# A change to a kernel

A Trainium2 kernel in raw Bass. Each change is traced through the code before it is run; then its result is given, and at the end why.

## The inputs

From the reference program:

~~~python
kernel_name = 'mk_seq_postln_d2_jaxref_r8_9ca7a5'
~~~

The reference program's inputs, by name, type and shape:

~~~text
L0_attn_x: float32 [8, 512, 128]
L0_attn_w_qkv: float32 [384, 128]
L0_attn_w_out: float32 [128, 128]
L0_attn_gamma: float32 [128]
L0_attn_beta: float32 [128]
L0_ffn_keys: float32 [16, 128]
L0_ffn_w1: float32 [16, 512, 128]
L0_ffn_b1: float32 [16, 512]
L0_ffn_w2: float32 [16, 128, 512]
L0_ffn_b2: float32 [16, 128]
L0_ffn_rw: float32 [16, 128]
L0_ffn_rb: float32 [16]
L1_attn_W_write: float32 [128, 128]
L1_attn_W_read: float32 [128, 128]
L1_attn_decay: float32 []
L1_attn_log_alpha: float32 []
L1_ffn_Wr: float32 [128, 8]
L1_ffn_Wg: float32 [8, 128, 512]
L1_ffn_Wu: float32 [8, 128, 512]
L1_ffn_Wd: float32 [8, 512, 128]
~~~

## The kernel

This version passes the check below. Parts that the changes do not touch are left out, as marked.

~~~python
from contextlib import ExitStack
import concourse.bass as bass
from concourse import mybir
F32 = mybir.dt.float32
BF16 = mybir.dt.bfloat16
U32 = mybir.dt.uint32
I32 = mybir.dt.int32
ALU = mybir.AluOpType
ACT = mybir.ActivationFunctionType
AX = mybir.AxisListType.X
P = 128
D = 128
B, L = 8, 512
T = L // P
NT = B * T
H, HD = 16, 8
HALF = 16
G = 4
# ... lines 19 to 22 left out
VG = 4 * HD
# ... lines 24 to 26 left out
QB, KB = 32, 64
# ... lines 28 to 35 left out
REGION = B * L + TILE
# ... lines 37 to 41 left out
XW = 2 * D + 2
RING = 4
W1_AT, W2_AT = 0, E0 * HID
WG_AT = 0
WU_AT = E1 * HID
WD_AT = 2 * E1 * HID
# ... lines 48 to 54 stand in the diff
C_EVEN = C_CAUSAL + L
C_COLS = C_EVEN + 1
CB_IDENT, CB_TRI, CB_ONES, CB_BAND, CB_SEL = 0, 128, 256, 384, 896
CB_COLS = CB_SEL + H * P
def max_tiles(experts, k):
    n = (B * L * k + experts * (TILE - 1)) // TILE
    return -(-n // RING) * RING
TILES = max_tiles(E0, K0)
FIN = 4
LOOK = 2
class Chain:
    def __init__(self, eng, sem, base=0):
        self.eng, self.sem, self.base, self.n = eng, sem, base, 0
    def link(self, ins):
        ins.then_inc(self.sem, 1)
        self.n += 1
        self.eng.wait_ge(self.sem, self.base + self.n)
        return ins
# ... lines 73 to 78 left out
def bc(ap, axis, n):
    ap = ap.unsqueeze(axis)
    shape = list(ap.shape)
    shape[axis] = n
    return ap.to_broadcast(shape)
def program(nc, x_in, w_all, wq_s, wk_s, wv_t, wo_t, gamma, beta, keys_t, rw_t, rb, b1, b2,
            w_write, w_read_t, decay, log_alpha, wr, const, const_b, out):
    ctx = ExitStack()
    with ctx:
        scope = ctx
        def sb(name, shape, dt=F32):
            return scope.enter_context(nc.sbuf_tensor(name, shape, dt))
        def pb(name):
            return ctx.enter_context(nc.psum_tensor(name, [P, 512], F32))
        def sem(name):
            return ctx.enter_context(nc.semaphore(name))
# ... lines 95 to 101 stand in the diff
        ident_b = cb[:, CB_IDENT:CB_IDENT + P]
        tri = cb[:, CB_TRI:CB_TRI + P]
# ... lines 104 to 106 left out
        row_no = cf[:, C_ROW:C_ROW + 1]
        steps = cf[:, C_STEP:C_STEP + E0]
        nmat = cf[:, C_NMAT:C_NMAT + L]
        even = cf[:, C_EVEN:C_EVEN + 1]
        causal = cf[:, C_CAUSAL:C_CAUSAL + L]
# ... lines 112 to 173 left out
        wqs = sb("wqs", [P, 512])
        wks = sb("wks", [P, 512])
# ... lines 176 to 178 left out
        mv = sb("mv", [P, T, 2])
        ve = sb("ve", [P, T])
# ... lines 181 to 187 stand in the diff
        one_of = sb("one_of", [P, G * 5 * HD])
        nm = sb("nm", [P, 2, H])
# ... lines 190 to 193 left out
        prob = sb("prob", [P, G, 4 * P])
        rden = sb("rden", [P, P])
        ao_t = sb("ao_t", [P, 2, L])
# ... lines 197 to 221 left out
        pm = [sb(f"pm{e}", [P, L - e * P]) for e in range(T)]
# ... lines 223 to 234 left out
        proj = [pb("proj0"), pb("proj1")]
        xbank = pb("xbank")
        num_ps, den_ps = avbank[:, 0:P], avbank[:, 384:512]
        lg_ps = proj[1][:, 0:T * E0].rearrange("p (t e) -> p t e", t=T)
        last_rk_ps = proj[1][:, P:P + T * E0].rearrange("p (t e) -> p t e", t=T)
# ... lines 240 to 243 left out
        h_bank, y_bank = s_bank + t_bank, [avbank, proj[0]]
        v_bank, ws_bank, r_bank = avbank, t_bank + s_bank, proj[0]
        x1_ts = [x1_t, x1_tl[:, :]]
        tiles = [max_tiles(E0, K0), max_tiles(E1, K1)]
        experts = [E0, E1]
        top = [K0, K1]
# ... lines 250 to 256 stand in the diff
         y2_ready, var3_ready, rstd3_ready, x2_ready, x2_turned, x2_copied, vv_ready, vv_copied,
         ws_ready, decayed, reads_ready, y3_ready, comb_done, out_ready, yf_ready, dlog_ready, x1_spread,
# ... lines 259 to 265 stand in the diff
                "y2_ready var3_ready rstd3_ready x2_ready x2_turned x2_copied vv_ready vv_copied "
                "ws_ready decayed reads_ready y3_ready comb_done out_ready yf_ready dlog_ready x1_spread "
# ... lines 268 to 286 left out
        x_tiles = x_in.rearrange("b (t p) d -> p (b t) d", p=P)
        def value_at(par, w):
# ... lines 289 to 294 stand in the diff
        def experts_of(eng, n, first, count):
            which = {nc.tensor: mybir.EngineType.PE, nc.scalar: mybir.EngineType.Activation}[eng]
# ... lines 297 to 313 left out
        def over_attention(eng, body, ch=None, steps=0):
# ... lines 315 to 327 left out
        LOADS, LOADS_ACT, LOADS_LATER = 13, 4, 5
# ... lines 329 to 333 left out
        def _(sp):
            for dst, src in [(xres[:, 0:T, :], x_tiles[:, 0:T, :]), (cf[:, 0:C_NMAT], const[:, 0:C_NMAT]),
# ... lines 336 to 342 left out
                sp.dma_start(dst, src).then_inc(loaded, 16)
            for dst, src in [(xres[:, T:NT, :], x_tiles[:, T:NT, :]), (wo[:, :], wo_t), (b1_sb[:, :], b1),
                             (wr_sb[:, :], wr), (cf[:, C_NMAT:C_COLS], const[:, C_NMAT:C_COLS])]:
                sp.dma_start(dst, src).then_inc(loaded_later, 16)
            half = H // 2
            band_of = const_b[:, CB_BAND:CB_BAND + P]
            far, near = band_of[2 * QB:3 * QB, 0:HALF], band_of[QB:2 * QB, HALF:HALF + KB]
            for j in range(P // QB):
                rows = slice(QB * j, QB * j + QB)
                whole = [k for k in range(3) if (j, k) not in ((0, 0), (P // QB - 1, 2))]
                sp.dma_start(mask_s[rows, whole[0]:whole[-1] + 1, :], bc(near, 1, len(whole))).then_inc(masks_in, 16)
            last = slice(P - QB, P)
            for dst, src in [(mask_s[0:QB, 0, 0:HALF], far), (mask_s[0:QB, 0, HALF:KB], near[:, HALF:KB]),
                             (mask_s[last, 2, KB - HALF:KB], far), (mask_s[last, 2, 0:KB - HALF], near[:, 0:KB - HALF])]:
                sp.dma_start(dst, src).then_inc(masks_in, 16)
# ... lines 358 to 364 left out
            sp.dma_start(mov[H:P, :, :], bc(const_b[0:P - H, CB_IDENT:CB_IDENT + MQ], 1, 2)).then_inc(masks_in, 16)
# ... lines 366 to 380 left out
            def expert_tiles(n):
# ... lines 382 to 403 left out
                def group(g):
                    first = type(g) is int and g == 0
                    second = type(g) is int and g == 1
                    rows = rows_of(0, RING) if first else rows_of(RING * g - RING, 2 * RING)
# ... lines 408 to 416 left out
                rows = rows_of(RING * more, RING)
                for u in range(RING):
                    numbers_of(rows[u], u, None if u < 2 else RING * more + u - 1, more)
            def load_outputs(n, b):
                dst, at = (gat0, gat1)[n], b % (2, FIN)[n]
# ... lines 422 to 450 left out
        def _(pool):
            def rows_from(n):
                k_n = top[n]
                for par in range(2):
                    ins = pool.iota(x1p[:, par, :, 0:k_n, 2 * D:XW].bitcast(I32), [[P * k_n, T], [1, k_n]],
                                    base=(par - 2) * L * k_n, channel_multiplier=k_n)
                return ins
            for edge in (slice(0, HALF), slice(HALF + L, 2 * HALF + L)):
                pool.memset(kst[:, :, :, edge], 0.0)
            pool.memset(one_of[:, :].rearrange("p (g x) -> p g x", g=G)[:, :, HD:5 * HD], 0.0)
            for n in range(2):
# ... lines 462 to 472 stand in the diff
                pool.tensor_tensor(rstd[:, :], ve[:, :], nhalf, ALU.pow).then_inc(rstd_ready, 1)
            def body(b, i, par, prev, nxt, nxt2):
                for w in range(NW):
                    for g in range(G):
# ... lines 477 to 488 left out
                    if w < CPB_0:
                        pool.wait_ge(hi_done, CPB_0 * b + w + 1)
                        at = (b * CPB_0 + w) * CH
                        pool.tensor_tensor(w0_lo[:, bass.ds(at, CH)], w_raw[:, w % 2, :],
                                           w0_hi[:, bass.ds(at, CH)], ALU.subtract).then_inc(lo_done, 1)
            def paced_scatter(par, w, g, win):
                pool.wait_ge(exp_done, G * win + g + 1)
# ... lines 496 to 506 left out
            def low_rows(n, b, par):
                pool.wait_ge(x1_high, B * n + b + 1)
                pool.tensor_tensor(x1p[:, par, :, 0, D:2 * D], x1f[:, :, :],
                                   x1p[:, par, :, 0, 0:D], ALU.subtract).then_inc(x1_low, 1)
# ... lines 511 to 519 left out
            def low_weights(b, i, par, k):
                c = CPB_1 * b + k
                pool.wait_ge(hi_done, CHUNKS_0 + c + 1)
                pool.tensor_tensor(w1_lo[:, bass.ds(c * CH, CH)], w_raw[:, (par * CPB_1 + k) % 2, :],
                                   w1_hi[:, bass.ds(c * CH, CH)], ALU.subtract).then_inc(lo_done, 1)
# ... lines 525 to 541 left out
            def final_scales(b):
# ... lines 543 to 548 left out
                pool.tensor_tensor(shift[:, :], minus_mean[:, :], rstd2[:, :], ALU.mult).then_inc(scaled, 1)
# ... lines 550 to 590 left out
        def _(dve):
# ... lines 592 to 595 left out
            dve.tensor_tensor(keys2[:, :], keys_sb[:, 0, :], keys_sb[:, 0, :], ALU.mult).then_inc(keys_ready, 1)
            dve.scalar_tensor_tensor(out=g_route[:, :], in0=keys_sb[:, 0, :], scalar=2.0, in1=keys_sb[:, 1, :],
                                     op0=ALU.mult, op1=ALU.add)
            dve.wait_ge(routes_ready, 1)
            ch.link(dve.tensor_tensor(c_route[:, :], rb_sb[:, :], rt_lg[:, 0, :], ALU.subtract))
            dve.tensor_reduce(fours[:, :], ident[:, RING:P].rearrange("p (a b) -> p a b", b=RING)[:, :, 0], AX.X, ALU.add)
            dve.tensor_copy(b2t[0:E0, :], b2_raw[0:E0, :])
            ch.link(dve.tensor_copy(b2_hi[32:32 + E0, :], b2_raw[32:32 + E0, :]))
            ch.link(dve.tensor_tensor(b2t[32:32 + E0, :], b2_raw[32:32 + E0, :], b2_hi[32:32 + E0, :], ALU.subtract))
            def stats(src, st, m, v, ready):
                for t in range(T):
                    ins = dve.bn_stats(st[:, t, :], src(t))
                ch.link(ins)
# ... lines 609 to 611 left out
                ch.link(ins)
                dve.tensor_scalar(v[:, :], m[:, :, 1], EPS, None, ALU.add).then_inc(ready, 1)
            def prep_stats(b):
                stats(lambda t: xres[:, b * T + t, :], stat, mv, ve, var_ready)
            def prep_xhat(b):
                dve.wait_ge(rstd_ready, b + 1)
                dve.wait_ge(xhat_turned, b)
                for t in range(T):
# ... lines 620 to 631 stand in the diff
                                  AX.X, ALU.max, negate=True).then_inc(max_done, 1)
            def split_max(b, phase):
                dve.wait_ge(max_done, 2 * G * b + G * phase + G)
# ... lines 635 to 637 left out
                ch.link(dve.tensor_copy(nmx[:, phase, :, :, 0:H // 2], nm_of))
                dve.tensor_tensor(nmx[:, phase, :, :, H // 2:H], nm_of, nmx[:, phase, :, :, 0:H // 2],
                                  ALU.subtract).then_inc(nm_split, 1)
            def divide(win, w, par, beside=None):
# ... lines 642 to 645 left out
                ch.link(dve.reciprocal(rden[:, 0:NQ[w]], den_ps[:, 0:NQ[w]]))
                dve.tensor_tensor(ao_t[:, par, lo:hi], num_ps[:, 0:NQ[w]], rden[:, 0:NQ[w]], ALU.mult).then_inc(ao_ready, 1)
            def take_logits(n, b):
                dve.wait_ge(lg_ready[n], b + 1)
                if n == 0:
                    dve.tensor_tensor(lg[:, :, :], lg_ps, bc(c_route[:, :], 1, T), ALU.add).then_inc(logits_taken, 1)
                    dve.wait_ge(logits_taken, b + 1)
                else:
                    ch.link(dve.tensor_copy(lg[:, :, 0:E1], rt_lg[:, :, 0:E1]))
            def choose(n):
# ... lines 656 to 665 left out
                dve.tensor_tensor(dtop[:, :, 0:k_n], mx8[:, :, 0:k_n], mx8[:, :, 0:1].to_broadcast([P, T, k_n]),
                                  ALU.subtract).then_inc(d_ready[n], 1)
                ch.link(dve.tensor_copy(idf[:, :, 0:k_n], ix8[:, :, 0:k_n]))
            def mark(n):
# ... lines 670 to 673 left out
                with nc.allow_low_precision(reason="the sums are 0 or 1"):
                    dve.tensor_reduce(mk, oh.rearrange("p t k e -> p t e k"), AX.X, ALU.add).then_inc(mask_ready[n], 1)
            def take_ranks(n, b, ranks):
                e_n = experts[n]
                dve.wait_ge(rank_ready[n], b + 1)
                dve.tensor_tensor(r2[:, :, 0:e_n], ranks[:, :, 0:e_n], bc(base_e[:, 0:e_n], 1, T),
                                  ALU.add).then_inc(rank_used[n], 1)
# ... lines 681 to 700 left out
            def next_rows(n, par):
                rows = x1p[:, par, :, 0:top[n], 2 * D:XW].bitcast(I32)
                dve.tensor_scalar(rows, rows, 2 * L * top[n], None, ALU.add)
            def tile_table(n):
# ... lines 705 to 707 left out
                dve.tensor_tensor(tails[0:1, 0:e_n], cnt[0:1, 0:e_n], base_e[0:1, 0:e_n], ALU.add).then_inc(tails_ready[n], 1)
# ... lines 709 to 723 left out
                dve.scalar_tensor_tensor(out=tile_e[:, 5:6], in0=tile_e[:, 2:3], scalar=tile_e[:, 3:4],
                                         in1=cnt[:, 0:1], op0=ALU.mult, op1=ALU.add).then_inc(table_ready[n], 1)
# ... lines 726 to 729 left out
            def expert_tiles(n):
                def group(g):
                    ch = Chain(dve, tile_step[n], 2 * RING * g)
                    for u in range(RING):
# ... lines 734 to 740 left out
                        if n == 0:
                            for half in range(2):
                                c = slice(2 * half, 2 * half + 2)
                                dve.wait_ge(act_done[n], 2 * j + half + 1)
                                ch.link(dve.tensor_copy(h_hi[:, par, c, :], act_out[:, par, c, :]))
                                dve.tensor_tensor(h_lo[:, par, c, :], act_out[:, par, c, :], h_hi[:, par, c, :],
                                                  ALU.subtract).then_inc(split_done[n], 1)
                        else:
                            for c in range(NC_H):
                                dve.wait_ge(act_done[n], NC_H * j + c + 1)
                                dve.tensor_tensor(hid[:, par, c, :], act_out[:, par, c, :], h_bank[c][:, TILE:2 * TILE],
                                                  ALU.mult).then_inc(gated, 1)
                            for half in range(2):
                                c = slice(2 * half, 2 * half + 2)
                                dve.wait_ge(gated_high, 2 * j + half + 1)
                                dve.tensor_tensor(h_lo[:, par, c, :], hid[:, par, c, :], h_hi[:, par, c, :],
                                                  ALU.subtract).then_inc(split_done[n], 1)
# ... lines 758 to 787 left out
            def decay_of(b, e):
                dve.wait_ge(ws_ready, T * b + e + 1)
                dve.tensor_tensor(pm[e][:, :], ws_bank[e][:, 0:L - e * P],
                                  decay_m[:, 0:L - e * P], ALU.mult).then_inc(decayed, 1)
            def linear_body(b, i, par, prev, nxt, nxt2):
                dve.wait_ge(reads_ready, b + 1)
                dve.scalar_tensor_tensor(out=y3[:, :, :].rearrange("p t d -> p (t d)"),
                                         in0=x2w[:, :, :].rearrange("p t d -> p (t d)"), scalar=2.0,
                                         in1=r_bank[:, :], op0=ALU.mult, op1=ALU.add).then_inc(y3_ready, 1)
# ... lines 797 to 829 left out
            def final_sums(b):
# ... lines 831 to 834 left out
                for k in range(K1):
                    for t in range(T):
                        before = xres[:, b * T + t, :] if k == 0 else yf[:, par, t, :]
                        ins = dve.scalar_tensor_tensor(out=yf[:, par, t, :], in0=gat1[:, b % FIN, t, k, :],
                                                       scalar=wres[:, b * T + t, k:k + 1], in1=before,
                                                       op0=ALU.mult, op1=ALU.add)
                    if k < K1 - 1:
                        ch.link(ins)
# ... lines 843 to 847 left out
            def residual(b):
                dve.wait_ge(o_ready, b + 1)
                dve.scalar_tensor_tensor(out=y[:, :, :].rearrange("p t d -> p (t d)"),
                                         in0=xres[:, bass.ds(b * T, T), :].rearrange("p t d -> p (t d)"), scalar=2.0,
                                         in1=proj[0][:, :], op0=ALU.mult, op1=ALU.add).then_inc(y_ready, 1)
# ... lines 853 to 855 left out
            def normalise(b, i, par, kept=True):
                if kept:
                    dve.wait_ge(x1_kept, b)
                dve.wait_ge(scattered[par], 16 * T * K0 * i)
# ... lines 860 to 869 stand in the diff
                        beside = None
# ... lines 871 to 873 left out
                    if w < 2:
# ... lines 875 to 881 stand in the diff
                    if w == 1:
# ... lines 883 to 902 stand in the diff
                            take_logits(0, b - 1)
# ... lines 904 to 906 left out
                    if w == 4 and nxt:
                        for g in range(G):
# ... lines 909 to 913 left out
                    if w == 4 and not nxt:
                        weigh(0, b - 1)
                        take_ranks(0, b - 1, last_rk_ps)
# ... lines 917 to 929 stand in the diff
            max_of(0, 0, 3)
# ... lines 931 to 953 left out
            dve.tensor_tensor(decay_m[:, :], decay_m[:, :], causal, ALU.mult).then_inc(decay_ready, 1)
# ... lines 955 to 970 left out
        def _(act):
            for dst, src in [(wqs[:, :], wq_s), (wks[:, :], wk_s), (cb[:, :], const_b), (wv[:, :], wv_t)]:
                act.dma_start(dst, src).then_inc(loaded_act, 16)
            act.wait_ge(loaded, 16 * LOADS)
            def prep(b):
# ... lines 976 to 984 stand in the diff
                    ins = nc.scalar.copy(value_at(par, w),
                                         proj[1][:, w * P:w * P + P].rearrange("p (t g d) -> p t g d", t=4, g=G))
                ins.then_inc(v_copied, 1)
                act.wait_ge(v_ready, 2 * b + 2)
                nc.scalar.copy(value_at(par, 4),
                               proj[0][:, 0:P].rearrange("p (t g d) -> p t g d", t=4, g=G)).then_inc(v_copied, 1)
            def lay_max(win, w):
                act.wait_ge(nm_ready, win + 1)
                nc.scalar.copy(mov[0:H, :, 0:NQ[w]], nm_ps[:, :, 0:NQ[w]]).then_inc(nm_laid, 1)
            def probs(win, w, g):
                act.wait_ge(st_ready, G * win + g + 1)
# ... lines 996 to 998 left out
            def high_rows(n, b, i, par):
                act.wait_ge(x1_ready, B * n + b + 1)
                act.wait_ge((scattered, scattered1)[n][par], 16 * T * top[n] * i)
                nc.scalar.copy(x1p[:, par, :, 0, 0:D], x1f[:, :, :]).then_inc(x1_high, 1)
            def spread(n, b, par):
                act.wait_ge(x1_low, B * n + b + 1)
                for t in range(T):
                    ins = nc.scalar.copy(x1p[:, par, t, 1:top[n], 0:2 * D].bitcast(F32),
                                         bc(x1p[:, par, t, 0, 0:2 * D].bitcast(F32), 1, top[n] - 1))
                ins.then_inc(x1_spread, 1)
            def keep(b):
                nc.scalar.copy(xres[:, bass.ds(b * T, T), :], x1f[:, :, :]).then_inc(x1_kept, 1)
            def copy_x1(b, bank):
# ... lines 1012 to 1021 stand in the diff
                    probs(win, w, 1)
# ... lines 1023 to 1029 stand in the diff
                    if w == 4 and not nxt:
                        route(0, b - 1)
                        spread(0, b - 1, 1 - par)
                    probs(win, w, 2)
                    probs(win, w, 3)
                    if w == 4 and nxt:
# ... lines 1036 to 1062 stand in the diff
                                       w_raw[:, w % 2, :]).then_inc(hi_done, 1)
                    if w == 4 and not nxt:
# ... lines 1065 to 1068 left out
            def expert_tiles(n):
                def take_out(j, u, use):
# ... lines 1071 to 1073 left out
                    nc.scalar.copy(ysb[:, u, :, :], y_bank[u % 2][:, 0:S2 * D].rearrange("p (s d) -> p s d", s=S2)
                                   ).then_inc(y_done[n], 1)
                def group(g):
                    es = experts_of(act, n, RING * g, RING) if n == 0 else None
                    for u in range(RING):
# ... lines 1079 to 1090 left out
                        else:
# ... lines 1092 to 1099 left out
                            for half in range(2):
                                c = slice(2 * half, 2 * half + 2)
                                act.wait_ge(gated, NC_H * j + 2 * half + 2)
                                nc.scalar.copy(h_hi[:, par, c, :], hid[:, par, c, :]).then_inc(gated_high, 1)
# ... lines 1104 to 1108 left out
            def keep_x2_turned(b):
                act.wait_ge(x2_turned, b + 1)
                nc.scalar.copy(x2_t[:, 1:L + 1], proj[1][:, :]).then_inc(x2_copied, 1)
            def keep_values(b):
                act.wait_ge(vv_ready, b + 1)
                nc.scalar.copy(vv[:, :, :].rearrange("p t d -> p (t d)"), v_bank[:, :]).then_inc(vv_copied, 1)
            def linear_body(b, i, par, nxt, nxt2):
                def high_weights(k):
                    at = par * CPB_1 + k
                    act.wait_ge(raw_in[at % 2], 16 * (CHUNKS_0 // 2 + CPB_1 * i + at // 2 + 1))
                    nc.scalar.copy(w1_hi[:, bass.ds((CPB_1 * b + k) * CH, CH)],
# ... lines 1120 to 1123 left out
                nc.scalar.copy(x1_tl[:, :], xbank[:, :]).then_inc(x1_copied, 1)
# ... lines 1125 to 1137 left out
            nc.scalar.activation(dlog[:, :], dexp[:, :], ACT.Ln, bias=1.0).then_inc(dlog_ready, 1)
            act.wait_ge(wc_ready, 1)
# ... lines 1140 to 1147 stand in the diff
            over_attention(act, body)
            high_rows(0, B - 1, B // 2 - 1, 1)
            copy_x1(B - 1, proj[0])
# ... lines 1151 to 1154 left out
            act.wait_ge(loaded_later, 16 * LOADS_LATER)
# ... lines 1156 to 1171 left out
        def _(pe):
# ... lines 1173 to 1177 left out
            def turn(b):
                pe.wait_ge(xhat_ready, b + 1)
# ... lines 1180 to 1197 stand in the diff
                for g in gs:
                    at = 2 * G * b + G * phase + g
                    if not (type(at) is int and at < 2):
                        pe.wait_ge(max_done, at - 1)
                    pe.matmul(s_bank[g % 2][:, :].rearrange("p (s t k) -> p s t k", s=2, t=4), ident_b,
                              bc(mask_s[:, phase:phase + 2, :], 2, 4), start=True, stop=True)
                for s in range(2):
                    for t in range(4):
                        for j in range(P // QB):
                            q = (2 * phase + s) * P + QB * j
                            for g in gs:
                                rows, at = slice(32 * g, 32 * g + 32), 4 * KB * s + KB * t
                                ins = pe.matmul(s_bank[g % 2][QB * j:QB * j + QB, at:at + KB], qst[rows, par, t, q:q + QB],
                                                kst[rows, par, t, q:q + KB], start=False, stop=True,
                                                skip_group_check=True, tile_position=(32 * g, QB * j))
                                if (s, t, j) == (1, 3, P // QB - 1):
                                    ins.then_inc(s_ready, 1)
            def turn_max(b, w):
# ... lines 1216 to 1219 left out
                for s in range(lo // P, (hi - 1) // P + 1):
                    q0, q1 = max(lo, P * s), min(hi, P * s + P)
                    for half in range(2):
                        ins = pe.matmul(nm_ps[:, half, q0 - lo:q1 - lo], nmx[:, s // 2, s % 2, half, :],
                                        ident_b[:, q0 - P * s:q1 - P * s], start=first, stop=True, skip_group_check=True)
                        first = False
                ins.then_inc(nm_ready, 1)
            def scores_t(win, w, par, gs):
                nq, lo = NQ[w], QLO[w]
                banks = [t_bank[g % 2][:, 0:4 * nq].rearrange("p (t q) -> p t q", t=4) for g in gs]
                for g in gs:
                    if g >= 2 or not (type(win) is int and win == 0):
                        pe.wait_ge(exp_done, G * win + g - 1)
                for t in range(4):
                    for g, bank in zip(gs, banks):
                        rows = slice(32 * g, 32 * g + 32)
# ... lines 1236 to 1239 left out
                for g, bank in zip(gs, banks):
                    for t in range(4):
                        c = 4 * g + t
                        ins = pe.matmul(bank[:, t, :], lay[:, (lo - WIN[w]) // HALF, c % (H // 2), :],
                                        mov[:, c // (H // 2), 0:nq], start=False, stop=True, skip_group_check=True)
                    ins.then_inc(st_ready, 1)
            def weighted(win, w, par, g):
                if g == 0 and not (w == 0 and type(win) is int and win == 0):
                    pe.wait_ge(ao_ready, win)
                pe.wait_ge(exp_done, G * win + g + 1)
                nq = NQ[w]
                ones = one_of[:, 4 * HD * g:4 * HD * g + 4 * HD]
                for dst in (num_ps, den_ps):
                    for t in range(4):
                        ins = pe.matmul(dst[32 * t:32 * t + 32, 0:nq],
                                        value_block(par, w, t, g) if dst is num_ps else ones,
                                        prob[:, g, t * nq:(t + 1) * nq],
                                        start=g == 0 and dst is num_ps, stop=True,
                                        skip_group_check=True, tile_position=(0, 32 * t))
                if g == G - 1:
                    ins.then_inc(av_ready, 1)
            def project_out(b, par):
                pe.wait_ge(ao_ready, NW * (b + 1))
                for t in range(T):
                    ins = pe.matmul(proj[0][:, t * P:(t + 1) * P], ao_t[:, par, t * P:(t + 1) * P], wo[:, :],
                                    start=True, stop=True)
# ... lines 1266 to 1274 stand in the diff
                    scores_t(win, w, par, (0, 1))
# ... lines 1276 to 1282 stand in the diff
                        weighted(win - 1, (w - 1) % NW, par if w > 0 else 1 - par, 3)
                    if w == 0:
                        if prev == 2:
                            ranks(0, b - 2, rk_ps)
                        if nxt:
                            pe.wait_ge(v_copied, 2 * (b + 1))
# ... lines 1289 to 1305 stand in the diff
                        if prev:
                            pe.wait_ge(logits_taken, b)
# ... lines 1308 to 1321 stand in the diff
                        ranks(0, b - 1, last_rk_ps)
                    if w < NW - 1:
# ... lines 1324 to 1337 stand in the diff
                    ins = pe.transpose(bank[:, t * P:(t + 1) * P], x1f[:, t, :], ident)
                ins.then_inc(x1_turned, 1)
            def logits(n, b, dst):
                pe.wait_ge(x1_copied, B * n + b + 1)
                for t in range(T):
                    ins = pe.matmul(dst[:, t, 0:experts[n]], x1_ts[n][:, t * P:(t + 1) * P], (g_route, wr_sb)[n][:, :],
                                    start=True, stop=True)
                ins.then_inc(lg_ready[n], 1)
            def ranks(n, b, dst):
# ... lines 1347 to 1350 left out
                dst, mk = dst[:, :, 0:e_n], mask[:, :, 0:e_n]
                pe.matmul(dst, tri, mk, start=True, stop=True)
                for t in range(T - 1):
                    pe.matmul(dst[:, t + 1:T, :], ones_b, bc(mk[:, t, :], 1, T - 1 - t), start=False,
                              stop=True, skip_group_check=True)
                pe.matmul(dst, ones_b, bc(carry_b[n][:, :], 1, T), start=False, stop=True,
                          skip_group_check=True).then_inc(rank_ready[n], 1)
            def tile_table(n):
# ... lines 1359 to 1362 left out
                for c in range(2):
                    pe.transpose(xbank[0:1, c * P:(c + 1) * P], tile_e[:, 4 + c:5 + c], ident)
# ... lines 1365 to 1367 left out
            def expert_tiles(n):
# ... lines 1369 to 1374 left out
                def outputs(j, u, e, last):
# ... lines 1376 to 1382 left out
                    for half in range(2):
                        pe.wait_ge(split_done[n], 2 * j + half + 1)
                        for k in range(S2):
                            dst, rows = y_bank[par][:, k * D:(k + 1) * D], slice(k * P, (k + 1) * P)
# ... lines 1387 to 1456 left out
                ranks(1, b, rank_ps)
# ... lines 1458 to 1465 stand in the diff
                scores(0, 0, 0, gs)
            pe.wait_ge(loaded_later, 16 * LOADS_LATER)
# ... lines 1468 to 1473 left out
            turn_x1(0, B - 1, proj[0])
# ... lines 1475 to 1486 left out
def constants():
    import numpy as np
    row = np.arange(P)
    cf = np.zeros((P, C_COLS), np.float32)
    cf[:, C_IDENT:C_IDENT + P] = np.eye(P)
    part = row % 32 // HD
# ... lines 1493 to 1513 left out
def kernel(**inputs):
# ... lines 1515 to 1527 left out
    cf, cb = constants()
# ... lines 1529 to 1557 left out
~~~

## The check

Each version is built for the chip and then run in the instruction-level simulator with its race detector on. The run must end, and the outputs must be finite and agree with the reference within bounds. A version can fail by a data race, a semaphore race, a deadlock, NaN or inf, wrong values, a read of memory that it has not written, or a refusal by the build. The simulator fills memory that was never written with NaN and refuses most reads of bytes that still belong to an earlier tile. The race detector takes semaphore waits and drains, with what follows from them, as order. Queue order serves between TensorE's matmuls and transposes, except in the row-tile case below; on another engine it does not order a compute instruction's write after an earlier compute instruction's read, whatever the distance. It also counts as data races, when nothing orders them, two engines on one PSUM bank and 32-partition quadrant, reads included; two matmuls from different row tiles of one tiling mode into one bank and quadrant; and two Pool instructions in which different Q7 cores both read or both write the same 16 partitions, the cores being counted from each operand's start partition. A wait on an engine's compute instruction covers its earlier compute instructions. Most reads of SBUF or PSUM bytes last written under another tensor's name are refused, padding included.

## Change 1, to the kernel above

~~~diff
--- before.py
+++ after.py
@@ -48,7 +48,7 @@
 SCALE = float(HD) ** -0.5
 DEPTH_SCALE = 12.0 ** -0.5
 DVE_STEPS = 21
-STACK_BANK = [1, 1, 1, 0, 1, 0, 1, 0]
+STACK_BANK = [1, 0] * 4
 DVE_STEPS_1 = 20
 C_IDENT, C_NEG, C_IOTA, C_BASE, C_NHALF, C_ROW, C_STEP = 0, 128, 130, 146, 162, 166, 167
 C_NMAT, C_CAUSAL = 183, 183 + L
@@ -95,7 +95,6 @@
         cf = sb("cf", [P, C_COLS])
         cb = sb("cb", [P, CB_COLS], BF16)
         ident = cf[:, C_IDENT:C_IDENT + P]
-        neg_low = cf[:, C_NEG:C_NEG + 2]
         iota_e = cf[:, C_IOTA:C_IOTA + E0]
         base_e = cf[:, C_BASE:C_BASE + E0]
         nhalf = cf[:, C_NHALF:C_NHALF + T]
@@ -181,7 +180,10 @@
         rstd = sb("rstd", [P, T])
         xh = sb("xh", [P, T, D])
         xn_t = sb("xn_t", [P, L])
-        hi16 = sb("hi16", [P, 2, L], BF16)
+        w_once = sb("w_once", [P, 2, P])
+        qk_half = sb("qk_half", [P, 2, 2, L], BF16)
+        rows_of_head = sb("rows_of_head", [P, 4 * HD])
+        spread_of = sb("spread_of", [P, 2, 2, G, 4, HD], BF16)
         qst = sb("qst", [P, 2, G, L], BF16)
         kst = sb("kst", [P, 2, G, L + 2 * HALF], BF16)
         vf = sb("vf", [P, 2, NW, 4, G * VG])
@@ -250,7 +252,7 @@
         xs = [nc.dram_tensor(f"xs{n}", [experts[n] * REGION, XW], BF16).ap() for n in range(2)]
         yt = [nc.dram_tensor(f"yt{n}", [B * L * top[n], D], F32).ap() for n in range(2)]
         (loaded, loaded_act, loaded_later, hi_done, lo_done, pool_step, dve_step, routes_ready, init_done, var_ready, rstd_ready, gated, gated_high,
-         xhat_ready, xhat_turned, xn_ready, proj_ready, half_ready, stack_ready, v_ready, v_copied,
+         xhat_ready, xhat_turned, xn_ready, proj_ready, half_ready, halves_split, built, stack_even, stack_odd, spread_ready, w_once_ready, v_ready, v_copied,
          s_ready, max_done, nm_ready, nm_split, st_ready, exp_done, av_ready, ao_ready, nm_laid, v_zero,
          o_ready, y_ready, var2_ready, rstd2_ready, x1_ready, x1_turned, x1_copied, x1_kept, x1_high, x1_low,
          stored, keys_ready, wc_ready, gamma_ready, decay_ready, expd_ready,
@@ -259,7 +261,7 @@
          to_init, masks_in, logits_taken) = [
             sem(n) for n in (
                 "loaded loaded_act loaded_later hi_done lo_done pool_step dve_step routes_ready init_done var_ready rstd_ready gated gated_high "
-                "xhat_ready xhat_turned xn_ready proj_ready half_ready stack_ready v_ready v_copied "
+                "xhat_ready xhat_turned xn_ready proj_ready half_ready halves_split built stack_even stack_odd spread_ready w_once_ready v_ready v_copied "
                 "s_ready max_done nm_ready nm_split st_ready exp_done av_ready ao_ready nm_laid v_zero "
                 "o_ready y_ready var2_ready rstd2_ready x1_ready x1_turned x1_copied x1_kept x1_high x1_low "
                 "stored keys_ready wc_ready gamma_ready decay_ready expd_ready "
@@ -289,6 +291,8 @@
             return vf[:, par, w, :, :].rearrange("p t (g x) -> p t g x", g=G)[:, :, :, 0:HD]
         def value_block(par, w, t, g):
             return vf[:, par, w, t, 3 * HD * g:3 * HD * g + 4 * HD]
+        def stack_of(par, j):
+            return qst[:, par, j, :] if j < G else kst[:, par, j - G, HALF:HALF + L]
         def more_groups(eng, n):
             return eng.value_load(table[0:1, TILES:TILES + 1], min_val=B * L * top[n] // (RING * TILE) - 1,
                                   max_val=tiles[n] // RING - 1)
@@ -462,11 +466,17 @@
                 pool.memset(carry[n][:, :], 0.0)
                 pool.memset(carry_b[n][:, :], 0.0)
             pool.memset(b2t[:, :], 0.0)
+            pool.memset(spread_of[:, :, :, :, :, :], 0.0)
             pool.memset(tail_rows[:, :, 0:2 * D], 0.0)
             pool.iota(tail_rows[:, :, 2 * D:XW].bitcast(I32), [[1, S2]], base=B * L * K0, channel_multiplier=S2)
             rows_from(0)
             pool.memset(ones_f[:, :], 1.0)
             pool.memset(one_of[:, :].rearrange("p (g x) -> p g x", g=G)[:, :, 0:HD], 1.0).then_inc(init_done, 1)
+            pool.wait_ge(loaded_act, 16 * LOADS_ACT)
+            for s in range(2):
+                ins = pool.tensor_copy(w_once[:, s, :].rearrange("p (h d) -> p h d", d=HD),
+                                       (wqs, wks)[s][:, :].rearrange("p (h x) -> p h x", x=4 * HD)[:, :, 0:HD])
+            ins.then_inc(w_once_ready, 1)
             pool.wait_ge(loaded, 16 * LOADS)
             def rstd_of(b):
                 pool.wait_ge(var_ready, b + 1)
@@ -620,12 +630,13 @@
                     ins = dve.tensor_scalar(xh[:, t, :], xres[:, b * T + t, :], mv[:, t, 0:1], rstd[:, t:t + 1],
                                             ALU.subtract, ALU.mult)
                 ins.then_inc(xhat_ready, 1)
-            def prep_stack(b, par, j):
-                dve.wait_ge(half_ready, 2 * G * b + j + 1)
-                dst = qst[:, par, j, :] if j < G else kst[:, par, j - G, HALF:HALF + L]
-                dve.scalar_tensor_tensor(out=dst, in0=hi16[:, j % 2, :], scalar=neg_low[:, j // G:j // G + 1],
-                                         in1=proj[STACK_BANK[j]][:, :], op0=ALU.mult,
-                                         op1=ALU.add).then_inc(stack_ready, 1)
+            def split_half(b, s):
+                dve.wait_ge(half_ready, 2 * b + s + 1)
+                dve.tensor_tensor(qk_half[:, s, 1, :], proj[1 - s][:, :], qk_half[:, s, 0, :],
+                                  ALU.subtract).then_inc(halves_split, 1)
+            def take_odd(b, par, j):
+                dve.wait_ge(built, 2 * G * b + j + 1)
+                dve.tensor_copy(stack_of(par, j), proj[STACK_BANK[j]][:, :]).then_inc(stack_odd, 1)
             def max_of(b, phase, g):
                 dve.wait_ge(s_ready, 2 * G * b + G * phase + g + 1)
                 dve.tensor_reduce(nm[:, :, 4 * g:4 * g + 4], s_bank[g % 2][:, :].rearrange("p (s t k) -> p s t k", s=2, t=4),
@@ -860,10 +871,9 @@
                 next_rows(0, par)
                 norm_apply(b + 1, lambda t: x1f[:, t, :], x1_ready)
             def body(b, i, par, prev, nxt, nxt2):
-                def stack(*js):
-                    for j in js:
-                        if nxt:
-                            prep_stack(b + 1, 1 - par, j)
+                def odd(j):
+                    if nxt:
+                        take_odd(b + 1, 1 - par, j)
                 for w in range(NW):
                     win = b * NW + w
                     if w > 0 or prev:
@@ -875,7 +885,9 @@
                         max_of(b, 1, 2 * w)
                         max_of(b, 1, 2 * w + 1)
                     if w == 0:
-                        stack(0, 1)
+                        if nxt:
+                            split_half(b + 1, 0)
+                            split_half(b + 1, 1)
                         if prev == 2:
                             weigh(0, b - 2)
                             place(0, b - 2, par)
@@ -883,20 +895,18 @@
                         if prev:
                             residual(b - 1)
                         split_max(b, 1)
-                        stack(2)
                         if prev:
                             residual_stats(b - 1)
-                        stack(3)
+                        odd(1)
                     if w == 2:
-                        stack(4)
+                        odd(3)
                         if nxt2:
                             prep_stats(b + 2)
-                        stack(5)
+                        odd(5)
                         if prev:
                             normalise(b - 1, i - 1 + par, 1 - par, prev == 2)
-                        stack(6)
+                        odd(7)
                     if w == 3:
-                        stack(7)
                         if nxt2:
                             prep_xhat(b + 2)
                         if prev:
@@ -917,13 +927,20 @@
                         place(0, b - 1, 1 - par)
             prep_stats(0)
             prep_xhat(0)
-            for j in range(2 * G):
-                prep_stack(0, 0, j)
-                if j == 1:
-                    dve.wait_ge(loaded_later, 16 * LOADS_LATER)
-                    prep_stats(1)
-                if j == 5:
-                    prep_xhat(1)
+            ch.link(dve.tensor_reduce(rows_of_head[:, :], ident.rearrange("p (t x) -> p x t", t=4), AX.X, ALU.add))
+            head_rows = rows_of_head[:, :].rearrange("p (g d) -> p g d", g=G)
+            for s, half, parts in ((0, 0, slice(0, 2)), (0, 1, slice(2, 4)), (1, 0, slice(0, 3, 2)), (1, 1, slice(1, 4, 2))):
+                ins = dve.tensor_copy(spread_of[:, s, half, :, parts, :], bc(head_rows, 2, 2))
+            ins.then_inc(spread_ready, 1)
+            split_half(0, 0)
+            split_half(0, 1)
+            take_odd(0, 0, 1)
+            dve.wait_ge(loaded_later, 16 * LOADS_LATER)
+            prep_stats(1)
+            take_odd(0, 0, 3)
+            take_odd(0, 0, 5)
+            prep_xhat(1)
+            take_odd(0, 0, 7)
             max_of(0, 0, 0)
             max_of(0, 0, 1)
             max_of(0, 0, 2)
@@ -976,9 +993,12 @@
                 act.wait_ge(xhat_turned, b + 1)
                 nc.scalar.activation(xn_t[:, :], proj[0][:, :], ACT.Identity, bias=gb[:, 1:2],
                                      scale=gb[:, 0:1]).then_inc(xn_ready, 1)
-            def half(b, j):
-                act.wait_ge(proj_ready, 2 * G * b + j + 1)
-                nc.scalar.copy(hi16[:, j % 2, :], proj[STACK_BANK[j]][:, :]).then_inc(half_ready, 1)
+            def half(b, s):
+                act.wait_ge(proj_ready, 2 * b + s + 1)
+                nc.scalar.copy(qk_half[:, s, 0, :], proj[1 - s][:, :]).then_inc(half_ready, 1)
+            def take_even(b, par, j):
+                act.wait_ge(built, 2 * G * b + j + 1)
+                nc.scalar.copy(stack_of(par, j), proj[STACK_BANK[j]][:, :]).then_inc(stack_even, 1)
             def values(b, par):
                 act.wait_ge(v_ready, 2 * b + 1)
                 for w in range(4):
@@ -1012,10 +1032,9 @@
                 act.wait_ge(x1_turned, b + 1)
                 nc.scalar.copy(x1_t, bank[:, :]).then_inc(x1_copied, 1)
             def body(b, i, par, prev, nxt, nxt2):
-                def halves(*js):
-                    for j in js:
-                        if nxt:
-                            half(b + 1, j)
+                def even(j):
+                    if nxt:
+                        take_even(b + 1, 1 - par, j)
                 for w in range(NW):
                     win = b * NW + w
                     probs(win, w, 0)
@@ -1023,7 +1042,7 @@
                     if w == 0 and nxt:
                         prep(b + 1)
                     if w == 2:
-                        halves(4)
+                        even(2)
                     if w == 3 and prev:
                         copy_x1(b - 1, proj[1])
                         high_rows(0, b - 1, i - 1 + par, 1 - par)
@@ -1036,27 +1055,23 @@
                         values(b + 1, 1 - par)
                     if w == 0 and prev == 2:
                         route(0, b - 2)
-                    if w == 0:
-                        halves(0)
+                    if w == 0 and nxt:
+                        half(b + 1, 0)
                     if w == 1:
-                        halves(2)
+                        even(0)
                     if w == 2:
-                        halves(5)
-                    if w == 3:
-                        halves(7)
+                        even(4)
                     if w < NW - 1:
                         lay_max(win + 1, w + 1)
                     elif nxt:
                         lay_max(win + 1, 0)
+                    if w == 0 and nxt:
+                        half(b + 1, 1)
                     if w == 0 and prev == 2:
                         spread(0, b - 2, par)
                         keep(b - 2)
-                    if w == 0:
-                        halves(1)
-                    if w == 1:
-                        halves(3)
                     if w == 2:
-                        halves(6)
+                        even(6)
                     if w < CPB_0:
                         act.wait_ge(raw_in[w % 2], 16 * (CPB_0 // 2 * b + w // 2 + 1))
                         nc.scalar.copy(w0_hi[:, bass.ds((b * CPB_0 + w) * CH, CH)],
@@ -1140,8 +1155,10 @@
             nc.scalar.activation(wc[:, :], avbank[:, 0:D], ACT.Identity, scale=alpha[:, 0:1])
             act.wait_ge(init_done, 1)
             prep(0)
-            for j in range(2 * G):
-                half(0, j)
+            for s in range(2):
+                half(0, s)
+            for j in range(0, 2 * G, 2):
+                take_even(0, 0, j)
             values(0, 0)
             act.wait_ge(masks_in, 16 * MASKS)
             lay_max(0, 0)
@@ -1180,18 +1197,29 @@
                 for t in range(T):
                     ins = pe.transpose(proj[0][:, t * P:(t + 1) * P], xh[:, t, :], ident)
                 ins.then_inc(xhat_turned, 1)
-            def stacks(b, j):
-                if j >= 1:
-                    pe.wait_ge(stack_ready, 2 * G * b + j - (j > 2))
-                src = (wqs if j < G else wks)[:, (j % G) * P:(j % G + 1) * P]
-                pe.matmul(proj[STACK_BANK[j]][:, :], src, xn_t[:, :], start=True, stop=True).then_inc(proj_ready, 1)
+            def project(b, s):
+                pe.matmul(proj[1 - s][:, :], w_once[:, s, :], xn_t[:, :], start=True, stop=True).then_inc(proj_ready, 1)
+            def stacks(b, *js):
+                for j in js:
+                    pe.wait_ge(halves_split, 2 * b + 2)
+                    if j >= 2:
+                        pe.wait_ge((stack_even, stack_odd)[j % 2], G * b + j // 2)
+                for half in range(2):
+                    for j in js:
+                        rows = slice(32 * (j % G), 32 * (j % G) + 32)
+                        ins = pe.matmul(proj[STACK_BANK[j]][:, :],
+                                        spread_of[rows, j // G, half, :, :, :].rearrange("p g x d -> p (g x d)"),
+                                        qk_half[rows, j // G, half, :], start=half == 0, stop=half == 1,
+                                        skip_group_check=True)
+                        if half == 1:
+                            ins.then_inc(built, 1)
             def values(b):
-                pe.wait_ge(stack_ready, 2 * G * b + 7)
+                pe.wait_ge(stack_even, G * b + G)
                 for w in range(4):
                     ins = pe.matmul(proj[1][:, w * P:(w + 1) * P], xn_t[:, WIN[w]:WIN[w] + P], wv[:, :],
                                     start=True, stop=True)
                 ins.then_inc(v_ready, 1)
-                pe.wait_ge(stack_ready, 2 * G * b + 8)
+                pe.wait_ge(stack_odd, G * b + G)
                 pe.matmul(proj[0][:, 0:P], xn_t[:, WIN[4]:WIN[4] + P], wv[:, :], start=True,
                           stop=True).then_inc(v_ready, 1)
             def scores(b, par, phase, gs):
@@ -1266,9 +1294,8 @@
                 ins.then_inc(o_ready, 1)
             def body(b, i, par, prev, nxt, nxt2):
                 def stack(*js):
-                    for j in js:
-                        if nxt:
-                            stacks(b + 1, j)
+                    if nxt:
+                        stacks(b + 1, *js)
                 for w in range(NW):
                     win = b * NW + w
                     before = w > 0 or prev
@@ -1276,7 +1303,8 @@
                     if w < 2:
                         scores(b, par, 1, (2 * w, 2 * w + 1))
                     if w == 4 and nxt:
-                        pe.wait_ge(stack_ready, 2 * G * (b + 2))
+                        pe.wait_ge(stack_even, G * (b + 2))
+                        pe.wait_ge(stack_odd, G * (b + 2))
                         scores(b + 1, 1 - par, 0, (0, 1))
                     if before:
                         weighted(win - 1, (w - 1) % NW, par if w > 0 else 1 - par, 2)
@@ -1289,17 +1317,15 @@
                             turn(b + 1)
                     if w == 1 and prev:
                         if nxt:
-                            pe.wait_ge(xn_ready, b + 2)
+                            pe.wait_ge(halves_split, 2 * (b + 2))
                         project_out(b - 1, 1 - par)
                     if w == 2:
-                        stack(4)
+                        stack(2, 3)
                     if w == 3 and prev:
                         if nxt:
-                            pe.wait_ge(stack_ready, 2 * G * (b + 1) + 7)
+                            pe.wait_ge(stack_even, G * (b + 2))
                         turn_x1(0, b - 1, proj[1])
                     scores_t(win, w, par, (2, 3))
-                    if w == 3:
-                        stack(7)
                     if w == 3 and prev:
                         logits(0, b - 1, lg_ps)
                     if w == 4 and nxt:
@@ -1308,14 +1334,13 @@
                         values(b + 1)
                     if w == 4 and nxt:
                         scores(b + 1, 1 - par, 0, (2, 3))
-                    if w == 0:
-                        if nxt:
-                            pe.wait_ge(xn_ready, b + 2)
+                    if w == 0 and nxt:
+                        pe.wait_ge(xn_ready, b + 2)
+                        project(b + 1, 0)
+                    if w == 1:
                         stack(0)
-                    if w == 1:
-                        stack(2)
                     if w == 2:
-                        stack(5)
+                        stack(4, 5)
                     weighted(win, w, par, 0)
                     weighted(win, w, par, 1)
                     if w == 4 and not nxt:
@@ -1324,14 +1349,14 @@
                         turn_max(b, w + 1)
                     elif nxt:
                         turn_max(b + 1, 0)
-                    if w == 0:
-                        stack(1)
+                    if w == 0 and nxt:
+                        project(b + 1, 1)
                     if w == 1:
                         if nxt and prev:
                             pe.wait_ge(y_ready, b)
-                        stack(3)
+                        stack(1)
                     if w == 2:
-                        stack(6)
+                        stack(6, 7)
             def turn_x1(n, b, bank):
                 pe.wait_ge(x1_ready, B * n + b + 1)
                 for t in range(T):
@@ -1458,8 +1483,12 @@
             turn(0)
             pe.wait_ge(xn_ready, 1)
             pe.wait_ge(loaded_act, 16 * LOADS_ACT)
-            for j in range(2 * G):
-                stacks(0, j)
+            pe.wait_ge(w_once_ready, 1)
+            for s in range(2):
+                project(0, s)
+            pe.wait_ge(spread_ready, 1)
+            for j in range(0, 2 * G, 2):
+                stacks(0, j, j + 1)
             values(0)
             pe.wait_ge(masks_in, 16 * MASKS)
             for gs in ((0, 1), (2, 3)):
~~~

### Trace

1. The hunks, in the diff's order.
- Constants: STACK_BANK becomes [1,0]*4. The `neg_low` view goes.
- SBUF: `hi16` goes. `w_once`, `qk_half`, `rows_of_head` and `spread_of` come.
- Semaphores: `stack_ready` goes. `halves_split`, `built`, `stack_even`, `stack_odd`, `spread_ready` and `w_once_ready` come.
- `stack_of` is a view helper for `qst`/`kst`.
- Pool: memset of `spread_of`, and two copies into `w_once`.
- DVE: `split_half` and `take_odd` replace `prep_stack`, in body and prologue. The prologue builds `spread_of`.
- ACT: `half(b, s)` and `take_even`, placed again in body and prologue.
- PE: `project` and a new `stacks`, with new waits in `values`, `body` and the prologue, on proj[0] and proj[1].

2. Names. The tuple and the string list the new semaphores in the same order: "halves_split built stack_even stack_odd spread_ready w_once_ready". The net is five more semaphores; the full list is partly unprinted. SBUF growth is 1024 (`w_once`) + 4096 (`qk_half`) − 2048 + 128 + 1024 = 4224 bytes per partition. The total cannot be formed.

3. Arithmetic. `w_once` takes the first 8 of each 32 columns, so projected row 8h+d is head h. The rows for j are 32(j%4) to +31, which are heads 4(j%4)..4(j%4)+3, the same heads as old columns (j%G)*P. `ident.rearrange("p (t x) -> p x t", t=4)` summed over t gives 1 where p%32 == x. `head_rows[p,g,d]` is thus 1 where p%32 = 8g+d. The output row 32g+8x+d gets half 0 or half 1 of that head. Does the hi/lo layout still give all products? q has hi in parts 0,1 and lo in 2,3; k has hi in 0,2 and lo in 1,3. The pairs are hh, hl, lh, ll, each once, so the full product stands whatever the old `neg_low` layout was. Selection by ones is exact in fp32, and the copy back to BF16 of a BF16 value is exact.

4. Shapes. The spread copy has out `[P, G, 2, HD]` and in `bc(head_rows, 2, 2)` = [P,4,2,8]; `slice(0,3,2)` and `slice(1,4,2)` give two parts each. The matmul is lhsT [32,128] BF16, rhs [32,512] BF16, output one bank. Row starts are 0, 32, 64, 96, legal start partitions by the Trainium skill's TensorE page. No `tile_position` is passed here, unlike in `scores`. Whether the builder derives row 96 by itself is not shown, so some doubt remains. The memset of `spread_of` spans six dims but is contiguous, 512 elements.

5. First reads. `spread_of`: Pool memsets it before its first `rstd_ready`. DVE's `prep_xhat(0)` waits `rstd_ready >= 1`, which covers the memset, and the spread copies follow it. `ch.link` orders `rows_of_head` before its reads. PE waits `spread_ready, 1`. `w_once`: Pool waits `loaded_act, 16 * LOADS_ACT` = 64, for the four ACT loads that include wqs and wks; PE waits `w_once_ready, 1`. All Pool operands start at partition 0, so core ownership agrees. Closed.

6. Prologue. PE `project(0,0)` writes proj[1] and `project(0,1)` proj[0], after `xn_ready, 1`, so ACT has read the turned data. ACT `half(0,s)` waits proj_ready 1, 2; DVE waits half_ready 1, 2 and incs `halves_split` to 2. `stacks(0,0,1)` waits 2. Both banks were then read by ACT and DVE. Pair (2,3) waits stack_even 1 and stack_odd 1; (4,5) waits 2; (6,7) waits 3. `built` goes 1..8; take_even waits 1,3,5,7 and take_odd 2,4,6,8. `values(0)` waits stack_even 4 before proj[1], then stack_odd 4 before proj[0]. Later scores have both waits behind them.

7. Could two row tiles meet in one bank? In a pair, j uses rows 32(j%4) in proj[1] and j+1 the next rows in proj[0]; halves 0 and 1 of one j share row tile and bank. The next writer of a bank, j+2, is in another row tile, but waits for the copy of j, which waited `built`. Closed. Starts: half 0 with start=True clears only its own bank's bits, and half 1 accumulates on the same columns.

8. Could `built` be met by the wrong increment? All eight come from PE. In a pair, j's increment comes before j+1's, and the Trainium skill's TensorE page says matmuls start and end in program order even across row tiles. `s_ready` in `scores` is counted the same way. Closed by that order.

9. Body, w=0, a middle trip b=3 (builds batch 4). PE has waited v_copied 8 before turning batch 4, then xn_ready 5, then `project(4,0)` into proj[1], weighted 0 and 1, turn_max, and `project(4,1)` into proj[0]. ACT: `half(4,0)` after probs 3, lay_max, `half(4,1)`. DVE: two max_of, then split_half twice. Does DVE block something PE needs between the projections? `weighted(win,...,0)` needs ao_ready of the previous window, whose divide precedes. turn_max for window 1 presumably needs only the phase-0 maxima, since phase 1 is split at w=1; its waits are left out. ACT's half 1 now precedes spread and keep, and needs only PE. No cycle is visible.

10. w=1. PE waits halves_split 10, so proj[0] is read out, then project_out(2) fills it. stack(0) goes to proj[1], turn_max, then `y_ready, 3` before stack(1) overwrites proj[0]. DVE runs residual(2), split_max, residual_stats, odd(1); all PE needs precedes odd(1). ACT takes even(0) before lay_max; stack(0) comes before turn_max on PE. With no prev, halves_split alone guards proj[0], and nothing else was written there.

11. w=2. stack(2,3) needs even(0), odd(1), both issued in w=1. ACT even(2) stands after probs 1 and before probs 2; scores_t(2,3) needs only exp of 0 and 1. DVE odd(3). stack(4,5) needs even(2), odd(3). ACT even(4) precedes lay_max; PE stack(4,5) precedes turn_max. stack(6,7) needs even(4), odd(5), and odd(5) stands before `normalise`, so normalise's waits cannot block it. even(6) and odd(7) close. No cycle.

12. w=3 and 4. turn_x1 into proj[1] waits stack_even G(b+2) = 20, so even(6) of batch 4 is done. `logits_taken` guards `values(b+1)`. The scores of b+1 wait both counts at 20. With nxt false every stack, half and odd is skipped, and no wait on them remains.

13. Overwrites of `qk_half`. ACT half(4,0) writes what stacks(3,...) read. It waits proj_ready 9, set by a later PE matmul than those reads. DVE's earlier read is ordered through halves_split, PE, proj_ready. DVE's write of slot 1 follows half_ready, hence the same PE point. `qst`/`kst` at 1-par: the batch b-1 readers on PE precede the `built` increments. Closed.

14. Chain counts. Neither the old prep_stack nor the new helpers link inside the body, so DVE_STEPS = 21 keeps its meaning. The prologue adds one link, which `ch.n` counts; how over_attention forms the base is left out.

15. Weighing. No race, cycle or value fault was found. The riskiest new access is a stack pair writing a bank from a new row tile, closed by `pe.wait_ge((stack_even, stack_odd)[j % 2], G * b + j // 2)`. The remaining doubts are the unprinted SBUF total and the build's view of the row-96 matmul with no tile position. The forecast is a pass.

Verdict before the run: it passes the check (chance of passing: 80 in 100).

### Result

The version passed the check. It also gave the right result on a Trainium2 chip.

## Why change 1 passed

A near version failed with a data race:

~~~text
PsumBankConflict: PSUM bank conflict (core 0): Activation READ(proj0) and the earlier PE WRITE(proj0) both use PSUM bank 5, partitions 0-31, and nothing orders them: the earlier instruction is PE instruction #12 and engine Activation is only synchronized with PE instructions through #8.
Prior Instruction I-7547 :  PE Matmult out=[dt.float32@proj0_set:[[512, 128], [1, 512]]] in=[dt.bfloat16@qk_half_set+66048:[[2048, 32], [1, 512]], dt.bfloat16@spread_of_set+16512:[[512, 32], [1, 128]]] start_tensor_calc=False stop_tensor_calc=True tile_size=(32, 128) tile_position=(32, 0)  update:S[built]++1
[cut]
~~~

From that version to this one:

~~~diff
--- before.py
+++ after.py
@@ -1202,5 +1202,5 @@
             def stacks(b, *js):
                 for j in js:
-                    pe.wait_ge(halves_split, 2 * b + j // G + 1)
+                    pe.wait_ge(halves_split, 2 * b + 2)
                     if j >= 2:
                         pe.wait_ge((stack_even, stack_odd)[j % 2], G * b + j // 2)
~~~

The tightest place is `stacks(0, 0, 1)`. The same two banks hold the projections: `project` writes `proj[1 - s]`, and `STACK_BANK = [1, 0] * 4` sends j=0 to proj[1] and j=1 to proj[0]. Both j belong to s=0, but j=1 overwrites the bank that holds the s=1 projection, which ACT `half` and DVE `split_half` still have to read. `pe.wait_ge(halves_split, 2 * b + 2)` makes PE wait for both splits. The second split waits `half_ready` 2, so it covers the ACT read too.

The near version waited `2 * b + j // G + 1`, which is 1 for b=0 and j=0 or 1. That shows only that proj[1] was read. Its message names a PE matmul into proj0 with `tile_position=(32, 0)`, rhs `qk_half` and update `built`. Row 32 and proj0 fit j=1, and the offsets fit half 1. The Activation read of proj0 is likely `half(0, 1)`; the message does not print that instruction. Activation was ordered after PE only through #8, and the write is #12.

The deciding rule is in the message: two engines on one PSUM bank and partitions 0-31 with nothing ordering them. The Trainium skill's PSUM page gives the same hazard per bank and quadrant. Later pairs are held as well by `stack_even` and `stack_odd`.

The trace in hindsight. Step 6 decided it: "`stacks(0,0,1)` waits 2. Both banks were then read by ACT and DVE." That is exactly what the near version lacked. The net of five semaphores, 4224 bytes, and the waits 8, 5, 10, 3 and 20 for b=3 all recount correctly.

The pass settles the open doubts of steps 2 and 4: the build found room and accepted row starts without a `tile_position`. The near message shows (32, 0) derived for row 32. Step 9 guessed at the left-out waits of `turn_max` ("presumably"), and step 14 left the base of the chain unseen. Step 15 named the `stack_even`/`stack_odd` wait as riskiest, whereas the near fault lay in the `halves_split` wait of step 6.

To carry over. When PSUM banks are reused for a second stage, index the wait by who last reads the bank being overwritten, not by which half of the data the new matmul consumes.
